# A change to a kernel

A Trainium2 kernel in raw Bass. Each change is traced through the code before it is run; then its result is given, and at the end why.

## The inputs

The reference program's inputs, by name, type and shape:

~~~text
x: float32 [8, 64, 224, 224]
L0_conv_W_id: float32 [64, 64, 3, 3]
L0_conv_b_id: float32 [64]
L0_conv_W_dl: float32 [64, 64]
L0_conv_b_dl: float32 [64]
L0_conv_W_al: float32 [64, 64]
L0_conv_b_al: float32 [64]
L0_conv_W1_low: float32 [4, 64]
L0_conv_W2_low: float32 [64, 4]
L0_conv_W_dh: float32 [192, 192]
L0_conv_b_dh: float32 [192]
L0_conv_W_ah: float32 [192, 192]
L0_conv_b_ah: float32 [192]
L0_conv_W1_high: float32 [12, 192]
L0_conv_W2_high: float32 [192, 12]
L0_conv_W_enc: float32 [64, 256, 3, 3]
L0_conv_b_enc: float32 [64]
~~~

## The kernel

This version passes the check below. Parts that the changes do not touch are left out, as marked.

~~~python
from collections import namedtuple
from contextlib import ExitStack
import numpy as np
import concourse.bass as bass
from concourse import mybir
ALU = mybir.AluOpType
ACT = mybir.ActivationFunctionType
AX = mybir.AxisListType
F32 = mybir.dt.float32
F16 = mybir.dt.float16
B, C, H, W = 8, 64, 224, 224
HW = H * W
G = 32
P = 128
HALF = H // 2
EPS = 1e-5
TAPS = 9
WP = W + 2
R = 8
# ... lines 20 to 26 stand in the diff
NSET = 6
VR = 2 * R
LB = B - 1
CR = 8
NCH = HALF // CR
PER = CR // 2
ER = 8
NE = H // ER
EH = ER + 2
CH = 4
NTILE = W // 4
# ... lines 38 to 42 left out
EN = ER * W // 2
D_EVEN_AT = 6952
# ... lines 45 to 50 left out
SX = CR * W
ROWS = HR * P
DEC_LO = [-0.07576571478927333, -0.02963552764599851, 0.49761866763201545, 0.8037387518059161,
          0.29785779560527736, -0.09921954357684722, -0.012603967262037833, 0.0322231006040427]
DEC_HI = [-0.0322231006040427, -0.012603967262037833, 0.09921954357684722, 0.29785779560527736,
          -0.8037387518059161, 0.49761866763201545, 0.02963552764599851, -0.07576571478927333]
MX = [0, 0, 6, 0, 0, 1, 1, 4, 5, 1, 3, 0, 0, 0, 3, 2]
MY = [0, 1, 0, 5, 2, 0, 2, 0, 0, 6, 0, 4, 6, 3, 5, 2]
NK = len(MX)
NF = 7
SUM_L = float(np.sum(DEC_LO) ** 3)
SUM_H = float(np.sum(DEC_LO) ** 2 * np.sum(DEC_HI))
NG = 2 * NF
NS1 = 2 * H + NG
# ... lines 65 to 71 stand in the diff
    system = np.array([at[m] * g[:, k] for m in range(4) for k in range(3)])
    wanted = np.array([[float(j == m + k) for j in range(NI)] for m in range(4) for k in range(3)])
    b = np.linalg.lstsq(system, wanted, rcond=None)[0]
    b[np.abs(b) < 1e-12] = 0.0
    b[5] /= STEP ** 3
    return b
def constants():
# ... lines 79 to 85 left out
    low, high = circulant(DEC_LO, 4) @ level2, circulant(DEC_HI, 4) @ level2
# ... lines 87 to 90 left out
    moved = np.concatenate([low.T @ basis.T, high.T @ basis.T], axis=1)
    fh = np.concatenate([low.T[:, :HR], moved[:, :NF], high.T[:, :HR], moved[:, NF:], low.T[:, HR:], high.T[:, HR:]], axis=1)
    fw = np.zeros((H, 2, NI, NTILE))
    bt = input_transform()
    for t in range(NTILE):
        for j in range(NI):
            if 0 <= 4 * t - 1 + j < W:
                fw[:, 0, :, t] += low[4 * t - 1 + j][:, None] * bt[:, j]
                fw[:, 1, :, t] += high[4 * t - 1 + j][:, None] * bt[:, j]
# ... lines 100 to 136 left out
def conv_preact(nc, t, out):
    x = t["x"]
    scratch = nc.dram_tensor("row_filtered", (2, HALF, H, P), F32, kind="Internal").ap()
    with ExitStack() as top:
        def sb(stack, name, shape, dt=F32):
            return stack.enter_context(nc.sbuf_tensor(name, shape, dt))
        def sem(stack, name):
            return stack.enter_context(nc.semaphore(name))
        ps = top.enter_context(nc.psum_tensor("ps", [P, 8, 512], F32))
        psum = [ps[:, i, :] for i in range(8)]
        partner = sb(top, "partner", [P, 3, P])
        mv_all = sb(top, "mv_all", [P, LB, 2])
        norm_all = sb(top, "norm_all", [P, B, 2])
        w_max = sb(top, "w_max", [P, 1])
        b_id = sb(top, "b_id", [P, 1])
        big = sb(top, "big", [P, 2 * ROWS])
        early, e_map = big[:, 0:2 * SX], big[:, 2 * SX:2 * ROWS]
        rows = [big[0:HALF, k * ROWS:k * ROWS + ROWS].rearrange("w (r s c) -> w r s c", r=HR, s=2) for k in range(2)]
        pool_of = sb(top, "pool_of", [P, C * W])
        e_max = sb(top, "e_max", [P, 4])
        einv = sb(top, "einv", [P, 1])
        emx = sb(top, "emx", [P, 7])
        unit = sb(top, "unit", [P, 1])
        shift = sb(top, "shift", [P, 4])
        rows_out = [sem(top, f"rows_out{k}") for k in range(2)]
        step_in = [sem(top, f"step_in{k}") for k in range(2)]
        with ExitStack() as mid:
            images, ahead = main(nc, x, t, out, ps, psum, sb, sem, top, pool_of, early, e_map, partner, mv_all, norm_all, w_max, unit)
            shared = [sb(mid, f"shared{k}", [P, NI * 3 * C]) for k in range(2)]
# ... lines 166 to 173 left out
            assert late + 4 * C <= ROWS
            xg = [pool_of[0:HALF, GS * g:GS * g + GS].rearrange("h (a c w) -> h a c w", a=2, c=CG) for g in range(NGR)]
            at = [0]
            def carve(lanes, n, dt, pattern, **sizes):
                v = pool_of[0:lanes, at[0]:at[0] + n]
                at[0] += n
                return (v if dt is F32 else v.bitcast(dt)).rearrange(pattern, **sizes)
            s_in = [carve(HALF, 2 * CH * P, F32, "w (h r e) -> w h r e", h=2, r=CH) for k in range(2)]
            scale_row = carve(P, C, F32, "p c -> p c")
            bias_row = carve(P, 2 * C, F32, "p (s c) -> p s c", s=2)
            halo_hl = carve(HALF, 2 * P, F16, "w (h k e) -> w h k e", h=2, k=2)
            assert at[0] <= 2 * GS
            fw = carve(HALF, 2 * 2 * VW, F16, "w (h b n) -> w h b n", h=2, b=2)
            assert at[0] <= 3 * GS
            s_hl = [carve(HALF, 2 * CH * P, F16, "w (h r k e) -> w h r k e", h=2, r=CH, k=2) for k in range(2)]
            in_second = at[0] - 2 * CH * P
            halo = pool_of[0:HALF, in_second:in_second + 2 * P].rearrange("w (h r e) -> w h r e", h=2, r=1)
            assert in_second + 2 * P <= 3 * GS <= at[0]
            inside = carve(P, 3 * NTILE, F16, "p (a b n) -> p a b n", a=3, b=2)
            spot = at[0]
            assert spot == D_EVEN_AT - 4 * MN and 3 * GS <= spot <= 4 * GS - 7 * C
            ab = carve(P, 4 * MN, F32, "p (k a n) -> p k a n", k=2, a=2)
            d_even = carve(P, 2 * EH * VW, F16, "p (b r s n) -> p b r s n", b=2, r=EH, s=2)
            bw = carve(P, 2 * C, F16, "p (i e) -> p i e", i=4)
            records7 = carve(P, NREC * 6, F32, "p (n k) -> p n k", k=6)
            assert at[0] <= SMALL_AT
# ... lines 200 to 208 left out
            sx = [early[:, SX // 2 * i:SX // 2 * i + SX // 2] for i in range(4)]
# ... lines 210 to 214 left out
            with ExitStack() as pre:
                u_sum = sb(pre, "u_sum", [HALF, 2, NG, C])
                mv = sb(pre, "mv", [HALF, C, 2])
# ... lines 218 to 222 left out
                c3 = {n: placed[n] if n in placed else sb(pre, n, list(t[n].shape)) for n in names}
                first = before_maps(nc, x, t, scratch, psum, sb, sem, rows, rows_out, step_in, xg, pool_of, spot, u_sum, mv, names, c3, partner, fw, halo, s_in,
                                    s_hl, halo_hl, shared, spare, w_max, b_id, scale_row, bias_row, norm_all, u32, b32, even,
                                    inside, e_max, einv, top, d_even, bw, link)
            maps = encoder(nc, x, t, scratch, rows[1], rows_out, step_in, ps, psum, sb, sem, top, weff, u32, b32, bn, b16, shift, inside, e_max, einv, b_id, early,
                           e_map, mv_all, fw, s_in, s_hl, halo_hl, d_even, ab, bw, records7, scale_row, bias_row, ahead, link)
# ... lines 229 to 260 left out
def shifted_rows(engine, v, bias_row):
    bias = bias_row[0:HALF, :, :].rearrange("w s c -> w (s c)").unsqueeze(1)
# ... lines 263 to 266 left out
def before_maps(nc, x, t, scratch, psum, sb, sem, rows, rows_out, step_in, xg, pool_of, spot, u_sum, mv, names, c3, partner, fw, halo, s_in,
# ... lines 268 to 270 left out
    with ExitStack() as s1:
# ... lines 272 to 277 left out
        root = sb(s1, "root", [P, 1])
# ... lines 279 to 288 left out
        diag = shared[1][0:C, 0:2 * C].rearrange("p (k c) -> p k c", k=2)
# ... lines 290 to 362 left out
        after = {"mean": 3, "variance": 9, "project": 15, "weigh": 23, "squeeze": 29, "excite": 33, "bias": 39,
                 "weights0": 45, "weights1": 49, "weights2": 53, "weights3": 57}
        stage_at = {n: s for s, n in after.items()}
        small, low_bank = psum[7], psum[6]
        def sync(sp):
            def load(k):
                wc, g = k // NGR, k % NGR
                for a, b, signal in ((0, 2, pair_in), (2, CG, group_in[0])) if k == 0 else ((0, CG, group_in[g]),):
                    for hc in range(2):
                        src = x[0, g * CG + a:g * CG + b, hc * HALF:hc * HALF + HALF, wc * HALF:wc * HALF + HALF]
                        sp.dma_start(xg[g][:, hc, a:b, :], src.rearrange("c h w -> h c w")).then_inc(signal, 16)
# ... lines 374 to 387 left out
            for s in range(2):
                sp.dma_start(w32[C * s:C * s + C, :, :], t["w_id"]).then_inc(w_in, 16)
# ... lines 390 to 423 left out
            for lane in (0, 32):
                sp.dma_start(b32[lane:lane + 6, :], brow.rearrange("a k y i e -> a (k y) (i e)")).then_inc(b32_in, 16)
# ... lines 426 to 431 left out
        def tensor(pe):
# ... lines 433 to 477 left out
            def bias():
# ... lines 479 to 545 left out
        def scalar(act):
            def excite():
# ... lines 548 to 551 left out
                act.activation(was_low, c3["wa_low"][:, :], ACT.Identity, scale=sg[0:C, 0:1]).then_inc(was_ready, 1)
                act.activation(bs[0:C, 0:1], c3["ba"][0:C, 0:1], ACT.Identity, scale=sg[0:C, 0:1]).then_inc(was_ready, 1)
# ... lines 554 to 558 left out
            def bias():
                act.wait_ge(sum_ready, 6)
                act.wait_ge(brow_zero, 1)
                for j, v in enumerate((-7 / 9, 14 / 9, 2 / 9, 28 / 27)):
                    act.activation(brow[:, 0, :, j, :], s_taps, ACT.Copy, scale=v).then_inc(brow_ready, 1)
                act.wait_ge(e_done, 1)
                for j, kx, v in ((0, 0, -1.0), (3, 2, -64 / 27)):
                    for n in range(2):
                        g = psum[6 + n][0:1, 0:CUT[n + 1] - CUT[n]].rearrange("p (y x e) -> p y x e", x=3, e=C)
                        act.activation(brow[:, 1, 2 * n:2 + n, j, :], g[:, :, kx, :], ACT.Copy, scale=v).then_inc(ends_ready, 1)
# ... lines 569 to 600 left out
        def vector(dve):
# ... lines 602 to 606 left out
            def spread(pairs):
# ... lines 608 to 622 left out
            def mean():
# ... lines 624 to 629 left out
                dve.tensor_tensor(dev[:, 0, :], dev[:, 0, :], mv[:, :, 1], ALU.add).then_inc(dev_ready, 1)
                step(dve.tensor_tensor_reduce(masked[:, 0, :], gm, c3["ident"][:, :], -1.0, 0.0, ALU.mult, ALU.add,
                                              neg_m[:, 0:1]))
            def variance():
# ... lines 634 to 636 left out
                dve.tensor_tensor_reduce(masked[:, 1, :], gvar.rearrange("p g a -> p (g a)"), c3["ident"][:, :],
                                         1.0, 0.0, ALU.mult, ALU.add, lane_var[:, 0:1]).then_inc(var_ready, 1)
            def second_project():
# ... lines 640 to 648 left out
                scale, shift = norm_all[:, 0, 0:1], norm_all[:, 0, 1:2]
# ... lines 650 to 665 left out
            def weigh():
# ... lines 667 to 672 left out
                dve.tensor_tensor(y[:, :], yd[:, :], yb[:, :], ALU.add).then_inc(y_ready, 1)
# ... lines 674 to 683 left out
            def bias():
# ... lines 685 to 771 left out
        def gpsimd(pool):
# ... lines 773 to 776 left out
            pool.tensor_tensor(root[:, :], lane_var[:, :], mhalf[:, :], ALU.pow).then_inc(root_ready, 1)
# ... lines 778 to 795 left out
def encoder(nc, x, t, scratch, rows_last, rows_out, step_in, ps, psum, sb, sem, top, weff, u32, b32, bn, b16, shift, inside, e_max, einv, b_id, early, e_map,
            mv_all,
            fw, s_in, s_hl, halo_hl, d_even, ab, bw, records, scale_row, bias_row, ahead, link):
    cleared, einv_ready, b32_in, act_rows, dve_rows, first_split, emx, _, _, spread_max, sx, stat_in, unit = link
    with ExitStack() as s4:
        d = [d_even, sb(s4, "d_odd", [P, 2, EH, 2, VW], F16)]
# ... lines 802 to 819 left out
        conv_done = sem(top, "conv_done")
# ... lines 821 to 827 left out
        map_done = sem(top, "map_done")
# ... lines 829 to 848 left out
        def part_of(n):
            v = e_map[:, n * EN:(n + 1) * EN] if n < NE else early[:, (n - NE) * EN:(n - NE + 1) * EN]
# ... lines 851 to 856 left out
        def sync(sp):
            def load(u):
                if u == HALF // CH - 1:
                    sp.wait_ge(rows_out[1], 80)
                sp.wait_ge(s_split, u - 3)
                for wc in range(2):
                    sp.dma_start(s_in[u % 2][:, wc, 0:rows_of(u), :].rearrange("w r e -> w (r e)"),
                                 scratch[wc, :, CH * u + 1:CH * u + 1 + rows_of(u), :].rearrange("w r e -> w (r e)"))\
                      .then_inc(step_in[u % 2], 16)
# ... lines 866 to 879 left out
            for u in (4, 5):
                load(u)
# ... lines 882 to 884 left out
            for step in range(NE):
                for i in range(CPS):
                    if i in (1, CPS - 1) and 2 * step + 6 + i // 2 // 3 < NU:
                        load(2 * step + 6 + i // 2 // 3)
                    if step:
                        load_stats(CPS * (step - 1) + 4 + i)
                if step < 3:
                    write(step + 1)
            sp.wait_ge(gen_done, tile_of(NE - 2, ER - 1))
            sp.wait_ge(aggregated, LB)
            ahead.weights_load(sp)
            for k in range(2):
# ... lines 897 to 902 stand in the diff
                if tile in (0, 1, 1 + CH):
                    pe.wait_ge(first_split, 1 + (tile + CH - 1) // CH)
                if tile == 1:
                    pe.wait_ge(act_rows, 5 * C // 2)
                    pe.wait_ge(dve_rows, 3 * C // 2)
                if k >= 3:
# ... lines 909 to 938 left out
            def conv(step, bank, pair):
                n = step % 2
                for place, i in enumerate(pair):
# ... lines 942 to 944 left out
                    for k, (a, b, sw, ky) in enumerate(pieces):
                        if step == 0 and place == 0 and k == 0:
                            pe.wait_ge(cleared, 3)
                            pe.wait_ge(weights_high, PAIRS.index(pair) + 1)
                        if step == 0 and place == 0 and k == 12:
                            pe.wait_ge(weights_low, PAIRS.index(pair) + 1)
# ... lines 951 to 964 left out
            for step in range(NE):
# ... lines 966 to 976 left out
                if step == NE - 1:
                    pe.wait_ge(pads_set, 1)
                    ahead.clear(pe, d[1][:, 0, 2, :, :].rearrange("p s w -> p (s w)"), range(4))
                    ahead.spread_rows(pe)
# ... lines 981 to 983 left out
                if step == NE - 2:
                    pe.wait_ge(aggregated, LB)
                    ahead.partners(pe)
# ... lines 987 to 989 left out
                conv(step, 6, (3, 4)).then_inc(conv_done, 1)
                if step:
                    pe.wait_ge(z_done, step)
                conv(step, 4, (0, 5)).then_inc(conv_done, 1)
            ahead.conv_first(pe)
            pe.wait_ge(ab_done, NE)
            pe.wait_ge(z_done, NE)
            ahead.conv_rest(pe)
        def scalar(act):
# ... lines 999 to 1007 left out
            def put(step):
# ... lines 1009 to 1012 left out
                for k in range(4):
                    ins = act.activation(o[:, k, :], z_of(step)[:, k, :], ACT.Identity, scale=e_max[:, k:k + 1], bias=b_id[:, 0:1])
                ins.then_inc(map_done, 1)
            def scale(step):
# ... lines 1017 to 1024 left out
                for k in (3, 1, 2):
                    ins = act.activation(side[:, k, :], ab[:, k % 2, 1, :], ACT.Identity, scale=2.0 ** k, bias=shift[:, k:k + 1])
                ins.then_inc(scaled, 1)
            def positive(step):
                act.wait_ge(z_done, step + 1)
                act.activation(side_of(step), z_of(step), ACT.Relu, scale=99.0).then_inc(pos_done, 1)
            def copy_second(step):
                act.wait_ge(conv_done, 2 * step + 1)
# ... lines 1033 to 1036 left out
                act.activation(ab[:, 1, :, :], ps[:, 5:7, MN:2 * MN], ACT.Identity, bias=shift[:, 0:1]).then_inc(second_copied, 1)
            def high_weights(g):
                act.activation(of_nodes(weff[0], g), of_nodes(u32, g), ACT.Identity, scale=einv[:, 0:1]).then_inc(weights_high, 1)
            def full_weights(g):
                act.activation(of_nodes(u32, g), of_nodes(u32, g), ACT.Identity, scale=einv[:, 0:1]).then_inc(weights_full, 1)
            def bias():
                act.wait_ge(cleared, 3)
                act.activation(bw[0:6, :, :].rearrange("p i e -> p (i e)"), b32[0:6, :], ACT.Identity, scale=einv[0:6, 0:1])
                act.activation(b16[32:38, :], b32[32:38, :], ACT.Identity, scale=einv[32:38, 0:1])
                act.activation(bn[0:38, :], b32[0:38, :], ACT.Identity, scale=einv[0:38, 0:1]).then_inc(bias_high, 1)
            def inner_bias():
                act.wait_ge(bias_summed, 1)
                for k, v in enumerate((1 / 2, 17 / 6, -13 / 18, 371 / 54)):
                    act.activation(shift[:, k:k + 1], psum[7][:, P:P + 1], ACT.Copy, scale=v * 9 / 14).then_inc(shift_set, 1)
            def between(tile):
                if tile == 2:
                    act.wait_ge(einv_ready, 1)
                if tile == 10:
                    bias()
                if tile in (2, 7, 13):
                    high_weights((2, 7, 13).index(tile))
                if tile in (6, 11, 15):
                    full_weights((6, 11, 15).index(tile))
                if tile in (4, 9):
                    split_hi((4, 9).index(tile) + 2)
# ... lines 1062 to 1064 left out
            for step in range(NE):
                m = (step + 1) % 2
                if step:
                    act.wait_ge(conv_done, 2 * step)
# ... lines 1069 to 1096 left out
                if step == 0:
                    split_hi(5)
                    for k in range(4):
                        act.activation(e_max[:, k:k + 1], emx[:, 6:7], ACT.Copy, scale=0.01 * STEP ** k).then_inc(e_max_set, 1)
                if step == NE - 1:
                    ahead.high(act, 1)
                    scale(step)
                    ahead.full(act, 1)
# ... lines 1105 to 1108 left out
            act.wait_ge(map_done, NE)
        def vector(dve):
# ... lines 1111 to 1115 left out
            def stat(j):
# ... lines 1117 to 1123 left out
                ins = dve.bn_stats(records[:, 2 * (k % CHN) + i, :], sx[k % 4][:, i * NT:i * NT + NT])
# ... lines 1125 to 1129 left out
            def pairs(step):
                dve.wait_ge(second_copied, step + 1)
                dve.tensor_tensor(ab[:, 0, :, :], ps[:, 5:7, 0:MN], ab[:, 1, :, :], ALU.add)
                ins = dve.tensor_tensor(ab[:, 1, :, :], ps[:, 5:7, 0:MN], ab[:, 1, :, :], ALU.subtract)
                ins.then_inc(ab_done, 1)
            def outer(step):
                dve.wait_ge(z_part, step + 1)
                dve.wait_ge(conv_done, 2 * step + 2)
                z = z_of(step)
                dve.tensor_tensor(z[:, 0, :], psum[4][:, 0:MN], z[:, 0, :], ALU.add)
                dve.tensor_tensor(z[:, 3, :], psum[4][:, MN:2 * MN], z[:, 3, :], ALU.add).then_inc(z_done, 1)
            ahead.dummies(dve)
            for k in range(FIRST):
                lo(k, 0, 1 + k)
            for step in range(NE):
                m = (step + 1) % 2
                if step and step + 1 < NE:
                    dve.wait_ge(conv_done, 2 * step)
# ... lines 1148 to 1157 left out
                if step == NE - 1:
                    outer(step - 1)
                    dve.wait_ge(conv_done, 2 * NE - 2)
                    dve.wait_ge(carried, NE - 1)
                    dve.wait_ge(stat_used, NCK)
                    ahead.spread(dve)
                    ahead.pads(dve)
                    ahead.build(dve)
                    ahead.split(dve, 0)
# ... lines 1167 to 1169 left out
                if step == NE - 2:
                    ahead.norms(dve)
# ... lines 1172 to 1175 left out
            ahead.split(dve, 1)
            outer(NE - 1)
        def gpsimd(pool):
# ... lines 1179 to 1195 left out
            def inner(step):
# ... lines 1197 to 1204 left out
                pool.tensor_tensor(z[:, 0, :], ab[:, 0, 0, :], ab[:, 0, 1, :], ALU.add)
                pool.wait_ge(scaled, step + 1)
                for k in (3, 1, 2):
                    ins = pool.tensor_tensor(z[:, k, :], side[:, k, :], ab[:, k % 2, 0, :], ALU.add)
                ins.then_inc(z_part, 1)
            def both_rows(step):
                pool.wait_ge(map_done, step + 1)
                if step % NB in MINIMAL:
                    rows = e_map[:, step * EN:(step + 1) * EN].rearrange("p (g q w) -> p g q w", g=2, q=2)
                    pool.tensor_tensor(rows[:, :, 1, :], rows[:, :, 1, :], rows[:, :, 0, :], ALU.add).then_inc(map_summed, 1)
            def leaky(step):
                pool.wait_ge(pos_done, step + 1)
                pool.tensor_tensor(z_of(step), z_of(step), side_of(step), ALU.add).then_inc(leaky_done, 1)
# ... lines 1218 to 1233 left out
            for step in range(NE):
# ... lines 1235 to 1250 left out
                if step == NE - 2:
                    pool.wait_ge(gen_done, tile_of(NE - 2, ER - 1))
                    pool.wait_ge(stat_used, NCK)
                    pool.wait_ge(leaky_done, step)
                    ahead.edges(pool)
                    ahead.root(pool)
                    ahead.sets(pool)
            inner(NE - 1)
# ... lines 1259 to 1270 stand in the diff
            return tail[:, late[0] - n:late[0]]
        def f16_rows(v, rows):
            return v.bitcast(F16).rearrange("p (r w) -> p r w", r=rows)
        def pooled(at, n):
            return pool_of[:, at:at + n]
        def weights_of(v):
            return v.bitcast(F16).rearrange("p (h s k e) -> p h s k e", h=2, s=NSET, k=3)
        AT_HI0 = D_EVEN_AT
        AT_W0 = AT_HI0 + 3 * HI_N
# ... lines 1280 to 1303 stand in the diff
        small = [SMALL_AT]
        def tiny(n):
            small[0] += n
            assert small[0] <= C * W
            return pool_of[:, small[0] - n:small[0]]
        quad = tiny(8 * LB).rearrange("p (a j k) -> p a j k", a=4, k=2)
        gsum = tiny(2 * LB).rearrange("p (k j) -> p k j", k=2)
        gmean, gvar, half7, root = [tiny(LB) for _ in range(4)]
        dev, dev2 = [tiny(4 * LB).rearrange("p (a j) -> p a j", a=4) for _ in range(2)]
        newt = tiny(2 * LB).rearrange("p (k j) -> p k j", k=2)
        x_in = [sem(top, f"x_in{i}") for i in range(XS)]
        weights_in = sem(top, "weights_in")
# ... lines 1316 to 1326 left out
        sums_split = sem(top, "sums_split")
# ... lines 1328 to 1334 left out
        twice_ready = sem(top, "twice_ready")
        m1_done = sem(top, "m1_done")
        b_seeded = sem(top, "b_seeded")
# ... lines 1338 to 1341 left out
        stored = [sem(top, f"stored{i}") for i in range(2)]
        partners_done = sem(top, "partners_done5")
        chain = sem(top, "chain")
        var_ready = sem(top, "var_ready5")
        root_ready = sem(top, "root_ready5")
        normed = sem(top, "normed")
# ... lines 1348 to 1354 stand in the diff
        def direct(j):
            return divmod(j, len(DIRECT))[0], DIRECT[j % len(DIRECT)]
        def minimal(j):
            return divmod(j, len(MINIMAL))[0], MINIMAL[j % len(MINIMAL)]
        def place_d(j):
            return 2 * j - 1 if j else 0
        def place_w(j):
            return min(2 * j + 2, ND + NW - 1)
        def band_at(k):
            return minimal(k // 2 - 1 + k % 2) if k == ND + NW - 1 or k and k % 2 == 0 else direct((k + 1) // 2)
        def fill_of(i, b):
            if b == TOP:
                return 2 * i if i else 1
            return 2 * i + 3 if i < B - 1 else 2 * B
        def load(sp, k):
            if k >= ND + NW:
                return
            i, b = band_at(k)
            if k >= XS:
                sp.wait_ge(split_done, k - XS + 1)
            for s in (1, 0):
                lo_row, hi_row = 0, RH
                if b == TOP and s == 0:
                    lo_row = 1
                if b == BOTTOM and s == 1:
                    hi_row = RH - 1
                row0 = HALF * s + R * b - 1
                sp.dma_start(xs[k % XS][C * s:C * s + C, lo_row * W:hi_row * W],
                             x[i, :, row0 + lo_row:row0 + hi_row, :].rearrange("c h w -> c (h w)")).then_inc(x_in[k % XS], 16)
        def landed(engine, k):
# ... lines 1385 to 1391 stand in the diff
        def high(act, j):
            i, b = direct(j)
            k = place_d(j)
            landed(act, k)
            if b == TOP:
                act.wait_ge(filled, fill_of(i, b))
            if j >= 2:
                act.wait_ge(g_done, 2 * j - 2)
            act.activation(x_hi[j % 2][:, :, 1:1 + W], xs[k % XS].rearrange("p (r w) -> p r w", w=W), ACT.Identity,
                           scale=norm_all[:, i, 0:1], bias=norm_all[:, i, 1:2]).then_inc(hi_ready, 1)
        def full(act, j):
            i, b = direct(j)
            v = xs[place_d(j) % XS]
            act.activation(v, v, ACT.Identity, scale=norm_all[:, i, 0:1], bias=norm_all[:, i, 1:2]).then_inc(full_ready, 1)
        def split(dve, j):
            i, b = direct(j)
# ... lines 1408 to 1410 left out
            ins = dve.tensor_tensor(x_lo[p][:, :, 1:1 + W], xs[place_d(j) % XS].rearrange("p (r w) -> p r w", w=W),
                                    x_hi[p][:, :, 1:1 + W], ALU.subtract)
            if b == TOP:
# ... lines 1414 to 1416 left out
                ins = dve.memset(x_lo[p][up, 0, :], 0.0)
            ins.then_inc(split_done, 1)
        def seed_direct(act, j, g):
            i, b = direct(j)
            if j:
                act.wait_ge(g_read[g], j)
            act.activation(g_bank[g], e_rows[:, :, b, g, :, :].rearrange("p r q w -> p r (q w)"), ACT.Identity,
                           scale=lane(r_out, i), bias=lane(mean_r, i)).then_inc(g_seeded, 1)
        def first_seed(act):
# ... lines 1426 to 1428 left out
        def pads(dve):
            for p in range(2):
                for buf in (x_hi[p], x_lo[p]):
                    dve.memset(buf[:, :, 0:1], 0.0)
                    dve.memset(buf[:, :, WP - 1:WP], 0.0).then_inc(pads_set, 1)
        def dummies(dve):
            dve.memset(half7, -0.5).then_inc(dummies_set, 1)
        def norms(dve):
# ... lines 1437 to 1445 left out
            step(dve.tensor_reduce(gsum[:, 0, :], quad[:, :, :, 0].rearrange("p a j -> p j a"), AX.X, ALU.add))
# ... lines 1447 to 1451 left out
            step(dve.tensor_tensor(dev[:, :, :], dev2[:, :, :], quad[:, :, :, 1], ALU.add))
            step(dve.tensor_reduce(gsum[:, 1, :], dev[:, :, :].rearrange("p a j -> p j a"), AX.X, ALU.add))
            dve.tensor_scalar(gvar[:, :], gsum[:, 1, :], 0.25, EPS, ALU.mult, ALU.add).then_inc(var_ready, 1)
            dve.wait_ge(root_ready, 1)
            step(dve.tensor_tensor(newt[:, 0, :], root[:, :], root[:, :], ALU.mult))
            step(dve.tensor_tensor(newt[:, 1, :], newt[:, 0, :], gvar[:, :], ALU.mult))
            step(dve.tensor_scalar(newt[:, 0, :], newt[:, 1, :], -0.5, 1.5, ALU.mult, ALU.add))
            step(dve.tensor_tensor(norm_all[:, 1:B, 0], root[:, :], newt[:, 0, :], ALU.mult))
            step(dve.scalar_tensor_tensor(norm_all[:, 1:B, 1], gmean[:, :], -1.0, norm_all[:, 1:B, 0], ALU.mult, ALU.mult))
# ... lines 1461 to 1467 left out
            dve.tensor_scalar(mean_r2, mean_r, 2.0, None, ALU.mult)
            dve.tensor_scalar(v_half, v_one, 0.5, None, ALU.mult)
            dve.tensor_scalar(v_neg, v_one, -0.5, None, ALU.mult)
            dve.wait_ge(weights_in, 48)
            for i in range(B):
                ins = dve.tensor_scalar(diag[:, i, :], ident[0:C, :], r_out[0:C, i:i + 1], None, ALU.mult)
            ins.then_inc(normed, 1)
        def partners(pe):
# ... lines 1476 to 1479 left out
        def spread_rows(pe):
            pe.wait_ge(normed, 1)
            pe.matmul(psum[7][:, 0:B * C], unit[0:C, 0:1].broadcast_to((C, P)), diag.rearrange("p i e -> p (i e)"), start=True, stop=True)\
              .then_inc(rows_spread, 1)
        def spread(dve):
            dve.wait_ge(rows_spread, 1)
            dve.tensor_copy(r_rows.rearrange("p i e -> p (i e)"), psum[7][:, 0:B * C]).then_inc(building, 1)
        def sets(pool):
            count = [0]
            def step(ins):
                count[0] += 1
# ... lines 1491 to 1497 stand in the diff
            step(pool.tensor_tensor(of(4), of(3), of(1), ALU.subtract))
# ... lines 1499 to 1512 stand in the diff
                ins = dve.scalar_tensor_tensor(v[:, s, 1, :], ident, lane(a, i), v[:, s, 1, :], ALU.mult, ALU.add)
            ins.then_inc(building, 1)
            dve.wait_ge(building, n + 2)
            hi, lo = [wt[i % 2][:, k, 3 * h:3 * h + 3, :, :].rearrange("p s k e -> p (s k e)") for k in range(2)]
            w32 = v.rearrange("p s k e -> p (s k e)")
            dve.tensor_copy(hi, w32).then_inc(building, 1)
            dve.wait_ge(building, n + 3)
            dve.tensor_tensor(lo, w32, hi, ALU.subtract).then_inc(building, 1)
            dve.wait_ge(building, n + 4)
            dve.sem_inc(building, 1)
        def build(dve):
            for h in range(2):
                build_part(dve, 0, h)
        def clear(pe, data, banks):
            for k in banks:
                mm = pe.matmul(psum[k][:, 0:NT], data[:, 0:P], data[:, 0:NT], start=True, stop=True)
            mm.then_inc(banks_set, 1)
        def product(pe, i, s, v, rows_of, bank, last):
            for kx in range(3):
                for h, u in ((0, 0), (1, 0), (0, 1)):
                    for r in range(2):
                        lanes = slice(C * r, C * r + C)
                        for k in range(2):
                            mm = pe.matmul(psum[bank + r][C * k:C * k + C, 0:NT], wt[i % 2][lanes, h, s, kx, :],
                                           v[u][lanes, rows_of(k), kx:kx + W], start=False, stop=last and kx == 2 and u == 1, skip_group_check=True)
            return mm
        def row(pe, j, g, ky):
            i, b = direct(j)
            return product(pe, i, ky, (x_hi[j % 2], x_lo[j % 2]), lambda k: slice(4 * k + 2 * g + ky, 4 * k + 2 * g + ky + 2), 2 * g, ky == 2)
        def first_direct(pe, j):
            pe.wait_ge(split_done, place_d(j) + 1)
            pe.wait_ge(g_seeded, 2 * j + 1)
            if direct(j)[1] == TOP:
                pe.wait_ge(building, 10 * direct(j)[0] + 11)
# ... lines 1547 to 1557 left out
        def product_m2(pe, j):
            pe.wait_ge(sums_split, j + 1)
            pe.wait_ge(a_seeded, j + 1)
            sums_product(pe, j, 4, lambda k: slice(12 + 2 * k, 14 + 2 * k)).then_inc(m2_done, 1)
        def product_m1(pe, j):
            pe.wait_ge(twice_ready, j + 1)
            sums_product(pe, j, 3, lambda k: slice(8 + 2 * k, 10 + 2 * k)).then_inc(m1_done, 1)
        def product_m0(pe, j):
            pe.wait_ge(b_seeded, j + 1)
# ... lines 1567 to 1570 left out
        def conv_first(pe):
# ... lines 1572 to 1574 left out
        def conv_rest(pe):
            clear(pe, x_hi[0].rearrange("p r w -> p (r w)"), range(4, 8))
            last_direct(pe, 0)
        def edges(pool):
            pool.memset(xs[0][up, 0:W], 0.0).then_inc(filled, 1)
        def root_of(pool):
            pool.wait_ge(dummies_set, 1)
            pool.wait_ge(var_ready, 1)
            pool.tensor_tensor(root, gvar, half7, ALU.pow).then_inc(root_ready, 1)
        def sync(sp):
            def store(i, b, p):
                for s in range(2):
                    for k in range(2):
                        row0 = HALF * s + R * b + 4 * k
                        sp.dma_start(out[i, :, row0:row0 + 4, :].rearrange("c h w -> c (h w)"),
                                     stage[p][C * k:C * k + C, s, :, :].rearrange("c g n -> c (g n)")).then_inc(stored[p], 16)
            def store_direct(j):
                for g in range(2):
                    sp.wait_ge(g_read[g], j + 1)
                store(*direct(j), 0)
            def store_minimal(j):
# ... lines 1596 to 1609 stand in the diff
        def scalar(act):
            def diffs_high(j):
                i, b = minimal(j)
                act.wait_ge(diffs_ready, j + 1)
                if j:
                    act.wait_ge(odd_done, j)
                act.activation(v_hi[:, 0:R, 1:1 + W], xs[place_w(j) % XS][:, 0:R * W].rearrange("p (r w) -> p r w", w=W), ACT.Identity,
                               scale=norm_all[:, i, 0:1]).then_inc(diffs_hi, 1)
            def sums_high(j):
                i, b = minimal(j)
                act.wait_ge(sums_ready, j + 1)
                if j:
                    act.wait_ge(m1_done, j)
                act.activation(v_hi[:, R:VR, 1:1 + W], sums.rearrange("p (r w) -> p r w", w=W), ACT.Identity,
                               scale=norm_all[:, i, 0:1]).then_inc(sums_hi, 1)
            def double(j):
                i, b = minimal(j)
# ... lines 1627 to 1633 stand in the diff
                if j:
                    act.wait_ge(stored[1], 64 * j)
                act.activation(stage[1][:, :, :, 0:W], a_bank.rearrange("p r (g w) -> p r g w", g=2), ACT.Identity,
                               scale=lane(m_out, i)).then_inc(even_read, 1)
            def read_second(j):
                i, b = direct(j)
                if j:
                    act.wait_ge(stored[0], 64 * j)
                act.wait_ge(g_done, 2 * j + 2)
                act.activation(stage[0][:, :, 1, :], g_bank[1], ACT.Identity, scale=lane(m_out, i)).then_inc(g_read[1], 1)
            def seed_minimal(j):
# ... lines 1645 to 1647 left out
                act.activation(a_bank.rearrange("p r (g w) -> p r g w", g=2), e_rows[:, :, b, :, 0, :], ACT.Identity,
                               scale=lane(r_out, i), bias=lane(mean_r, i)).then_inc(a_seeded, 1)
            act.wait_ge(banks_set, 2)
            for q in range(-1, NW):
                if q >= 0:
                    diffs_high(q)
                if q >= 0 and q + 2 < ND:
                    high(act, q + 2)
                if q >= 0:
                    double(q)
                if q >= 0 and q + 2 < ND:
                    full(act, q + 2)
                if q + 2 < ND:
# ... lines 1661 to 1667 left out
                if q + 1 < ND:
                    read_second(q + 1)
                if q + 2 < ND:
                    seed_direct(act, q + 2, 1)
        def vector(dve):
            def neighbour_sums(j):
                i, b = minimal(j)
                k = place_w(j)
                if j:
                    dve.wait_ge(sums_split, j)
# ... lines 1678 to 1680 left out
                v = xs[k % XS].rearrange("p (r w) -> p r w", w=W)
                odd, even = v[:, 1:R:2, :], v[:, 2:R + 1:2, :]
                half = [sums[:, CH * W * h:CH * W * h + CH * W].rearrange("p (r w) -> p r w", w=W) for h in range(2)]
                dve.scalar_tensor_tensor(half[0], odd, lane(neg_two, i), even, ALU.add, ALU.add)
                dve.tensor_tensor(half[1], even, odd, ALU.subtract).then_inc(sums_ready, 1)
            def differences(j):
                v = xs[place_w(j) % XS]
                dve.wait_ge(sums_ready, j + 1)
                dve.tensor_tensor(v[:, 0:R * W], v[:, 0:R * W], v[:, 2 * W:RH * W], ALU.subtract).then_inc(diffs_ready, 1)
            def sums_low(j):
                i, b = minimal(j)
                dve.wait_ge(sums_hi, j + 1)
                dve.scalar_tensor_tensor(v_lo[:, R:VR, 1:1 + W], sums.rearrange("p (r w) -> p r w", w=W), norm_all[:, i, 0:1],
                                         v_hi[:, R:VR, 1:1 + W], ALU.mult, ALU.subtract).then_inc(sums_split, 1)
            def diffs_low(j):
                i, b = minimal(j)
                dve.wait_ge(diffs_hi, j + 1)
                dve.scalar_tensor_tensor(v_lo[:, 0:R, 1:1 + W], xs[place_w(j) % XS][:, 0:R * W].rearrange("p (r w) -> p r w", w=W),
                                         norm_all[:, i, 0:1], v_hi[:, 0:R, 1:1 + W], ALU.mult, ALU.subtract).then_inc(split_done, 1)
            def read_first(j):
                i, b = direct(j)
                if j:
                    dve.wait_ge(stored[0], 64 * j)
                dve.wait_ge(g_done, 2 * j + 1)
                dve.tensor_scalar(stage[0][:, :, 0, :], g_bank[0], lane(m_out, i), None, ALU.mult).then_inc(g_read[0], 1)
            def seed_odd(j):
                dve.wait_ge(m1_done, j + 1)
# ... lines 1708 to 1719 stand in the diff
            dve.wait_ge(banks_set, 2)
# ... lines 1721 to 1733 stand in the diff
                    split(dve, q + 2)
                if q >= 0:
                    seed_odd(q)
                if q + 1 < NW:
                    differences(q + 1)
                    sums_low(q + 1)
            odd_rows(NW - 1)
        def tensor(pe):
            pe.wait_ge(v_pads_set, 4)
            for q in range(NW):
                j = q + 1
                if j < ND:
                    first_direct(pe, j)
                product_m2(pe, q)
                if j < ND:
                    middle_direct(pe, j)
                product_m1(pe, q)
                if j < ND:
# ... lines 1752 to 1754 left out
        def gpsimd(pool):
# ... lines 1756 to 1758 left out
            def fill_top(i):
                k = place_d(len(DIRECT) * i)
                pool.wait_ge(split_done, k - XS + 1)
                pool.memset(xs[k % XS][up, 0:W], 0.0).then_inc(filled, 1)
            def fill_bottom(i):
                k = place_w(len(MINIMAL) * i + len(MINIMAL) - 1)
                pool.wait_ge(split_done, k - XS + 1)
                pool.tensor_copy(xs[k % XS][dn, (RH - 1) * W:RH * W], mean[dn, i:i + 1].broadcast_to((C, W))).then_inc(filled, 1)
            for i in range(B):
                if i + 1 < B:
                    fill_top(i + 1)
# ... lines 1770 to 1776 stand in the diff
    from concourse.bass_utils import run_bass_kernel_spmd
    a = {k.replace("L0_conv_", ""): np.asarray(v) for k, v in inputs.items()}
    r1 = C // 16
    def columns(low, high):
        m = np.zeros((96, 3), np.float32)
        m[:C, 0], m[:, 1], m[:, 2] = low, high[:96], high[96:]
        return m
    enc = a["W_enc"].transpose(1, 2, 3, 0).reshape(4 * C, TAPS * C)
    arrays = dict(
        constants(),
        x=a["x"],
        w_id=a["W_id"].transpose(1, 2, 3, 0).reshape(C, TAPS, C),
# ... lines 1789 to 1807 left out
    out = nc.dram_tensor("out", (B, C, H, W), F32, kind="ExternalOutput").ap()
# ... lines 1809 to 1811 left out
~~~

## The check

Each version is built for the chip and then run in the instruction-level simulator with its race detector on. The run must end, and the outputs must be finite and agree with the reference within bounds. A version can fail by a data race, a semaphore race, a deadlock, NaN or inf, wrong values, a read of memory that it has not written, or a refusal by the build. The simulator fills memory that was never written with NaN and refuses most reads of bytes that still belong to an earlier tile.

## Change 1, to the kernel above

~~~diff
--- before.py
+++ after.py
@@ -20,7 +20,7 @@
 NB = HALF // R
 RH = R + 2
 NT = 2 * W
-XS = 3
+XS = 4
 NREC = HALF // 2
 MINIMAL = (2, 4, 6, 8, 10, 12, 13)
 DIRECT = tuple(b for b in range(NB) if b not in MINIMAL)
@@ -65,7 +65,7 @@
 SUBBAND = [1, 2, 3]
 Programs = namedtuple("Programs", "sync tensor scalar vector gpsimd")
 Link = namedtuple("Link", "cleared einv_ready b32_in act_rows dve_rows first_split emx emax_part emax_all spread_max sx stat_in unit")
-Ahead = namedtuple("Ahead", "load weights_load dummies pads norms spread build normed high full split edges root partners sets spread_rows clear first_seed conv_first conv_rest")
+Ahead = namedtuple("Ahead", "load weights_load dummies pads norms spread build normed high full split edges root partners sets keep first_kept spread_rows clear first_seed conv_first conv_rest")
 def input_transform():
     at = np.array([[p ** k for p in NODES] + [1.0 if k == 3 else 0.0] for k in range(4)])
     g = np.array([[p ** k for k in range(3)] for p in NODES] + [[0.0, 0.0, 1.0]])
@@ -897,6 +897,9 @@
                 ahead.load(sp, k)
             sp.wait_ge(conv_done, 2 * NE)
             ahead.load(sp, 2)
+            ahead.first_kept(sp)
+            sp.wait_ge(map_done, NE)
+            ahead.load(sp, 3)
         def tensor(pe):
             def gen(tile, lhs):
                 k = tile if tile < FIRST else (tile - FIRST) % ER
@@ -1259,12 +1262,14 @@
             leaky(NE - 1)
             both_rows(NE - 2)
             both_rows(NE - 1)
+            pool.wait_ge(conv_done, 2 * NE)
+            ahead.keep(pool)
         return Programs(sync, tensor, scalar, vector, gpsimd)
 def main(nc, x, t, out, ps, psum, sb, sem, top, pool_of, early, e_map, partner, mv_all, norm_all, w_max, unit):
     HI_N, V_N = RH * WP // 2, VR * WP // 2
     SET_N, TMP_N = NSET * 3 * C, NSET * 3 * C // 2
     with ExitStack() as s5:
-        tail = sb(s5, "tail", [P, RH * W + 4 * NT * 2 + V_N + SET_N + TMP_N])
+        tail = sb(s5, "tail", [P, RH * W + 4 * NT * 2 + V_N + SET_N + SET_N // 2])
         late = [0]
         def carve(n):
             late[0] += n
@@ -1280,24 +1285,24 @@
         AT_R = AT_W0 + SET_N
         AT_S = AT_R + B * C
         assert AT_S + 2 * CH * W <= SMALL_AT - NREC * 6
-        xs = [pooled(0, RH * W), pooled(RH * W, RH * W), carve(RH * W)]
-        base = pooled(2 * RH * W, SET_N).rearrange("p (s k e) -> p s k e", s=NSET, k=3)
-        twice = pooled(2 * RH * W + SET_N, 4 * W).rearrange("p (r n) -> p r n", r=2)
-        assert 2 * RH * W + SET_N + 4 * W <= D_EVEN_AT
+        xs = [pooled(0, RH * W), pooled(RH * W, RH * W), carve(RH * W), pooled(2 * RH * W, RH * W)]
+        assert 3 * RH * W <= D_EVEN_AT
         x_hi = [f16_rows(pooled(AT_HI0, HI_N), RH), f16_rows(pooled(AT_HI0 + 2 * HI_N, HI_N), RH)]
-        x_lo = [f16_rows(pooled(AT_HI0 + HI_N, HI_N), RH), f16_rows(early[:, RH * W:RH * W + HI_N], RH)]
+        x_lo = [f16_rows(pooled(AT_HI0 + HI_N, HI_N), RH), f16_rows(early[:, V_N:V_N + HI_N], RH)]
         sums = pooled(AT_S, 2 * CH * W)
-        first_made = sums[:, 0:TMP_N].rearrange("p (s k e) -> p s k e", s=NSET // 2, k=3)
+        made = sums[:, 0:TMP_N].rearrange("p (s k e) -> p s k e", s=NSET // 2, k=3)
         lanes_of = pooled(SMALL_AT - NREC * 6, C + 10 * B)
         ident = lanes_of[:, 0:C]
         inv, m_out, r_out, v_one, v_half, v_neg, neg_two, mean, mean_r, mean_r2 = [lanes_of[:, C + B * k:C + B * k + B] for k in range(10)]
-        diag = early[0:C, RH * W:RH * W + B * C].rearrange("p (i e) -> p i e", i=B)
+        diag = early[0:C, V_N:V_N + B * C].rearrange("p (i e) -> p i e", i=B)
         r_rows = pooled(AT_R, B * C).rearrange("p (i e) -> p i e", i=B)
         v_hi = f16_rows(early[:, 0:V_N], VR)
         stage = [carve(4 * NT).rearrange("p (s g n) -> p s g n", s=2, g=2) for k in range(2)]
         v_lo = f16_rows(carve(V_N), VR)
         wt = [weights_of(pooled(AT_W0, SET_N)), weights_of(carve(SET_N))]
-        made = carve(TMP_N).rearrange("p (s k e) -> p s k e", s=NSET // 2, k=3)
+        base = [v.rearrange("p (s k e) -> p s k e", s=NSET // 2, k=3) for v in (early[:, V_N + HI_N:V_N + HI_N + TMP_N], carve(TMP_N))]
+        early_base = xs[3][:, 0:TMP_N].rearrange("p (s k e) -> p s k e", s=NSET // 2, k=3)
+        twice = stage[1][:, :, :, W:NT]
         e_rows = e_map[:, 0:NE * EN].rearrange("p (r b g q w) -> p r b g q w", r=2, b=NB, g=2, q=2)
         g_bank = [ps[:, 2 * g:2 * g + 2, 0:NT] for g in range(2)]
         a_bank, b_bank = ps[:, 4:6, 0:NT], ps[:, 6:8, 0:NT]
@@ -1348,7 +1353,7 @@
         sets_made = sem(top, "sets_made")
         rows_spread = sem(top, "rows_spread")
         building = sem(top, "building")
-        built = sem(top, "built")
+        kept = sem(top, "kept")
         TOP, BOTTOM = 0, NB - 1
         up, dn = slice(0, C), slice(C, P)
         ND, NW = B * len(DIRECT), B * len(MINIMAL)
@@ -1385,7 +1390,7 @@
             engine.wait_ge(x_in[k % XS], 32 * (k // XS) + 32)
         def weights_load(sp):
             for s in range(2):
-                sp.dma_start(base[C * s:C * s + C, 0:3, :, :].rearrange("p s k e -> p (s k) e"), t["w_id"]).then_inc(weights_in, 16)
+                sp.dma_start(base[0][C * s:C * s + C, :, :, :].rearrange("p s k e -> p (s k) e"), t["w_id"]).then_inc(weights_in, 16)
             sp.dma_start(ident, t["ident"]).then_inc(weights_in, 16)
         def lane(v, i):
             return v[:, i:i + 1]
@@ -1491,7 +1496,7 @@
                 ins.then_inc(sets_made, 1)
                 pool.wait_ge(sets_made, count[0])
             def of(s):
-                return base[:, s, :, :].rearrange("p k e -> p (k e)")
+                return (base[0], early_base)[s // 3][:, s % 3, :, :].rearrange("p k e -> p (k e)")
             pool.wait_ge(weights_in, 48)
             step(pool.tensor_scalar(of(5), of(2), -1.0, None, ALU.mult))
             step(pool.tensor_tensor(of(3), of(0), of(2), ALU.add))
@@ -1499,14 +1504,21 @@
             step(pool.tensor_tensor(of(3), of(3), of(1), ALU.add))
             step(pool.tensor_scalar(of(4), of(4), 0.5, None, ALU.mult))
             step(pool.tensor_scalar(of(3), of(3), 0.5, None, ALU.mult))
+        def keep(pool):
+            pool.tensor_copy(base[1].rearrange("p s k e -> p (s k e)"), early_base.rearrange("p s k e -> p (s k e)")).then_inc(kept, 1)
+        def first_kept(sp):
+            sp.wait_ge(kept, 1)
+            sp.wait_ge(building, 11)
         def build_part(dve, i, h):
             n = 10 * i + 1 + 5 * h
-            v = made if i else first_made
+            v = made
             flat = v.rearrange("p s k e -> p (s k) e")
             if i == 0 and h == 0:
                 dve.wait_ge(sets_made, 6)
+            if i == 1 and h == 1:
+                dve.wait_ge(kept, 1)
             dve.wait_ge(building, n)
-            dve.tensor_tensor(flat, base[:, 3 * h:3 * h + 3, :, :].rearrange("p s k e -> p (s k) e"),
+            dve.tensor_tensor(flat, (base[h] if i or h == 0 else early_base).rearrange("p s k e -> p (s k) e"),
                               r_rows[:, i, :].unsqueeze(1).broadcast_to((P, 9, C)), ALU.mult).then_inc(building, 1)
             dve.wait_ge(building, n + 1)
             for s, a in (((1, v_one),), ((0, v_half), (1, v_neg)))[h]:
@@ -1596,14 +1608,14 @@
                 sp.wait_ge(even_read, j + 1)
                 sp.wait_ge(odd_read, 2 * j + 2)
                 store(*minimal(j), 1)
-            load(sp, 3)
-            load(sp, 4)
+            load(sp, XS)
+            load(sp, XS + 1)
             for q in range(NW):
                 store_direct(q)
                 if q:
                     store_minimal(q - 1)
-                load(sp, 2 * q + 5)
-                load(sp, 2 * q + 6)
+                load(sp, 2 * q + XS + 2)
+                load(sp, 2 * q + XS + 3)
             store_minimal(NW - 1)
             for p in range(2):
                 sp.wait_ge(stored[p], 64 * ND)
@@ -1627,7 +1639,8 @@
                 act.wait_ge(m2_done, j + 1)
                 if j:
                     act.wait_ge(b_seeded, j)
-                act.activation(twice, a_bank, ACT.Identity, scale=-2.0, bias=lane(mean_r2, i)).then_inc(twice_ready, 1)
+                    act.wait_ge(stored[1], 64 * j)
+                act.activation(twice, a_bank.rearrange("p r (g w) -> p r g w", g=2), ACT.Identity, scale=-2.0, bias=lane(mean_r2, i)).then_inc(twice_ready, 1)
             def even_rows(j):
                 i, b = minimal(j)
                 act.wait_ge(even_done, j + 1)
@@ -1708,12 +1721,11 @@
                 dve.wait_ge(twice_ready, j + 1)
                 if j:
                     dve.wait_ge(odd_read, 2 * j)
-                dve.tensor_tensor(b_bank, a_bank, twice, ALU.add).then_inc(b_seeded, 1)
+                dve.tensor_tensor(b_bank.rearrange("p r (g w) -> p r g w", g=2), a_bank.rearrange("p r (g w) -> p r g w", g=2), twice, ALU.add).then_inc(b_seeded, 1)
             def odd_rows(j):
                 i, b = minimal(j)
                 dve.wait_ge(odd_done, j + 1)
-                if j:
-                    dve.wait_ge(stored[1], 64 * j)
+                dve.wait_ge(b_seeded, j + 1)
                 for r in range(2):
                     dve.scalar_tensor_tensor(stage[1][:, r, :, W:NT], b_bank[:, r, :].rearrange("p (g w) -> p g w", g=2), lane(m_out, i),
                                              e_rows[:, r, b, :, 1, :], ALU.mult, ALU.add).then_inc(odd_read, 1)
@@ -1721,13 +1733,14 @@
             for q in range(-1, NW):
                 if q > 0:
                     odd_rows(q - 1)
+                i, b = direct(q + 1) if q + 1 < ND else (B, 0)
+                if i + 1 < B and b in DIRECT[2:4]:
+                    dve.wait_ge(sums_split, q + 1)
+                    build_part(dve, i + 1, DIRECT.index(b) - 2)
                 if q + 1 < NW:
                     neighbour_sums(q + 1)
                 if q >= 0:
                     diffs_low(q)
-                i, b = direct(q + 1) if q + 1 < ND else (B, 0)
-                if i + 1 < B and b in DIRECT[2:4]:
-                    build_part(dve, i + 1, DIRECT.index(b) - 2)
                 if q + 1 < ND:
                     read_first(q + 1)
                 if q >= 0 and q + 2 < ND:
@@ -1770,7 +1783,7 @@
                 fill_bottom(i)
         ahead = Ahead(load=load, weights_load=weights_load, dummies=dummies, pads=pads, norms=norms, spread=spread, build=build,
                       normed=lambda act: act.wait_ge(normed, 1), high=high, full=full, split=split, edges=edges, root=root_of, partners=partners,
-                      sets=sets, spread_rows=spread_rows, clear=clear, first_seed=first_seed, conv_first=conv_first, conv_rest=conv_rest)
+                      sets=sets, keep=keep, first_kept=first_kept, spread_rows=spread_rows, clear=clear, first_seed=first_seed, conv_first=conv_first, conv_rest=conv_rest)
         return Programs(sync, tensor, scalar, vector, gpsimd), ahead
 def kernel(**inputs):
     import concourse.bacc as bacc
~~~

### Trace

1. Hunks in order.
- `XS` goes from 3 to 4, so there are four `xs` slots and four `x_in` semaphores.
- `Ahead` gains `keep` and `first_kept`.
- The encoder's sync adds `first_kept`, a wait on `map_done`, and `load(sp, 3)`.
- The encoder's pool adds a wait on `conv_done` and `keep`.
- The tail's last term is now `SET_N // 2`. `xs[3]` takes pool_of. `x_lo[1]` and `diag` move within `early`. `base` becomes two halves plus `early_base`. `twice` moves into `stage[1]`. `made` moves into `sums`.
- Semaphore `built` becomes `kept`.
- `weights_load`, `of` and `build_part` follow the new base.
- Main's sync load indices are written with XS.
- `double` gains a wait on `stored[1]`, `odd_rows` swaps one wait for another, and `seed_odd` changes views.
- `build_part` in the vector loop moves ahead of `neighbour_sums`.

2. Space. RH*W = 2240, V_N = 1808, HI_N = 1130, SET_N = 1152, TMP_N = 576. The tail was 2240 + 3584 + 1808 + 1152 + 576 = 9360 and stays so. Its carves are xs[2] 2240, two stages 3584, v_lo 1808, wt[1] 1152 and base[1] 576, again 9360. `xs[3]` is pool words 4480..6720, under 6952. `early` has 2*SX = 3584 words: v_hi 0..1808, x_lo[1] 1808..2938, base[0] 2938..3514. All fit and are disjoint.

3. Does `weights_load` into early 2938..3514 hit live statistics? `sx[3]` is early 2688..3584. Sync passes `sp.wait_ge(aggregated, LB)` first, and aggregation follows all `bn_stats`. That line closes it. `diag` at 1808..2320 lies in sx[2] and is written in `norms`, which works from the aggregated values.

4. Do encoder maps live in early above 1792? `part_of` gives 896-word slots. The bodies of `z_of` and `side_of` are left out. In the earlier version pads of x_lo[1] were written at 2240 onward before `outer(NE - 1)`, so a last map in slot 2 or 3 would have destroyed them. The last live slots are therefore inferred to be 0 and 1, ending at 1792, below the new start 1808. `diag` is read by `spread_rows`, and DVE's `spread` waits `rows_spread` before `pads` touches the same words.

5. Pool words 4480..5056 (`early_base`). With s_in 2048, rows 192, halo_hl 256 and fw 1344, s_hl[0] is 3840..4864 and s_hl[1] 4864..5888. `sets` is called after `pool.wait_ge(gen_done, tile_of(NE - 2, ER - 1))`, the same count that released these words to the old weights DMA. The writes are of(5), of(3), of(4), each chained by `sets_made`. `of` maps s = 0..2 to base[0], which is filled under `weights_in` 48, and 3..5 to early_base. Every read has its writer.

6. `keep` copies early_base to base[1], tail words 8784..9360. The tail shares space with encoder buffers such as `d_odd`. Pool has passed `both_rows(NE - 1)`, which waits `map_done` NE, and `conv_done` 2*NE. Convolutions and map outputs are finished. The copy is SBUF to SBUF, legal on GpSimd. Each Q7 core copies only its own partitions, so the Trainium skill's GPSIMD page warning about partitions another core wrote does not bite, and `sets_made` was waited as well.

7. Can load(3) overwrite early_base too soon? Building counts: spread gives 1; part h=0 (n=1) goes 2, 3, 4, 5, then sem_inc 6; h=1 (n=6) ends at 11. `sp.wait_ge(building, 11)` covers DVE's read in build(0,1), and `kept` covers pool's copy. xs[3] also covers `inside` and ab up to 6720; `sp.wait_ge(map_done, NE)` comes after inner, scale and leaky of the last step. The uses of `inside` are left out. No cycle appears: keep and build(0) need only weights_load and earlier loads, issued before. build(1,1) reads base[1] after `dve.wait_ge(kept, 1)`.

8. Ring of four. Load(4) waits split_done 1 and load(5) waits 2. In trip q, load(2q+6) waits 2q+3, which is diffs_low(q), and load(2q+7) waits 2q+4, which is split(q+2). Before, loads 2q+5 and 2q+6 waited on the same numbers. At q=0: 3 and 4. At q=27: 57 and 58. At q=55: indices 116 and 117 return at `k >= ND + NW`. Band k+4 reuses x_in[k%4] only after band k was split, hence landed, so increments of the two loads never mix. Fills use the same XS formula: fill_top(1) has k=13, waits 10, and writes slot 1. fill_bottom(7) has k=111, waits 108. The load skips the filled rows.

9. `twice` is stage[1][:, :, :, W:NT], shape P×2×2×224, matching both bank views. double(j) overwrites odd rows that store_minimal(j-1) reads. Its new wait `stored[1], 64 * j` equals four DMAs of 16 per band. seed_odd(j-1) is covered by `b_seeded, j`. seed_odd has one PSUM input and one SBUF input, which the Trainium skill's PSUM page permits.

10. odd_rows(j) lost its stored wait. It now waits `b_seeded, j + 1`; that followed `twice_ready` j+1, which followed stored 64*j. It also orders the overwrite after seed_odd's read of `twice`. For j=0 the tail is free, since m2_done follows the encoder's convolutions.

11. Does the new ACT wait deadlock? store_minimal(j-1) needs even_read j, odd_read 2j and store_direct(j). The odd rows come at DVE trip j's start and need odd_done j only. read_first(j) and read_second(j) are in trip j-1. Sync's preceding loads need split(j+1), also trip j-1. even_rows(j-1) is called in left-out lines, yet a_bank cannot be reseeded for j before it. None needs double(j). At j=1: even_read 1, odd_read 2, all earlier.

12. `made` inside `sums`. DIRECT is 0,1,3,5,7,9,11, so builds for image i+1 fall at q = 7i+1 and 7i+2. `dve.wait_ge(sums_split, q + 1)` says sums_low(q) is complete, which had waited sums_hi q+1, so both readers of sums are done. That wait was met by trip q-1's own instruction. build_part ends with `building, n + 4`, so its last read of made is complete before neighbour_sums(q+1) writes. Had build stayed after neighbour_sums, live sums would be lost; the move prevents it.

13. wt reuse. At q=7i+1, odd_rows(7i) has waited odd_done 7i+1 and read_first(7i+1) has waited its g_done, so PE is past every product of image i-1. The building counts are unchanged, so PE's waits keep their meaning. No printed line still uses `built`.

14. Weighing. No fault was found. The riskiest new access is double(j) writing `twice` over the stage that a store DMA reads; `act.wait_ge(stored[1], 64 * j)` closes it. Next is load(3) over early_base, closed by `first_kept`. Residual doubt sits in left-out lines on early slots and `inside`. The forecast is a pass.

Verdict before the run: it passes the check (chance of passing: 87 in 100).

### Result

The version passed the check. It also gave the right result on a Trainium2 chip.

## Why change 1 passed

A near version failed with a data race:

~~~text
RaceCondition: Single-core race (core 0)
READ(d_odd) without proper synchronization with prior op WRITE(tail) which is Pool instruction #336, but this READ is only synchronized with Pool instructions through #330.
Prior Instruction I-41283 :  PL TensorScalarPtr wait:S[sets_made]>=5 out=[dt.float32@tail_set+8784:[[9360, 128], [1, 192]]] in=[dt.float32@tail_set+8784:[[9360, 128], [1, 192]], 0.5] op0=AluOpType.mult reverse0=False op1=AluOpType.bypass reverse1=False apply_transpose=False is_tensor_scalar_addr=False is_scalar_tensor_tensor=False is_tensor_tensor_scan=False negate_second_output=False  update:S[sets_made]++1
[cut]
~~~

From that version to this one (the hunks that bear on the fault; 3 others are left out):

~~~diff
--- before.py
+++ after.py
@@ -898,4 +898,5 @@
             sp.wait_ge(conv_done, 2 * NE)
             ahead.load(sp, 2)
+            ahead.first_kept(sp)
             sp.wait_ge(map_done, NE)
             ahead.load(sp, 3)
@@ -1262,4 +1263,6 @@
             both_rows(NE - 2)
             both_rows(NE - 1)
+            pool.wait_ge(conv_done, 2 * NE)
+            ahead.keep(pool)
         return Programs(sync, tensor, scalar, vector, gpsimd)
 def main(nc, x, t, out, ps, psum, sb, sem, top, pool_of, early, e_map, partner, mv_all, norm_all, w_max, unit):
@@ -1299,4 +1302,5 @@
         wt = [weights_of(pooled(AT_W0, SET_N)), weights_of(carve(SET_N))]
         base = [v.rearrange("p (s k e) -> p s k e", s=NSET // 2, k=3) for v in (early[:, V_N + HI_N:V_N + HI_N + TMP_N], carve(TMP_N))]
+        early_base = xs[3][:, 0:TMP_N].rearrange("p (s k e) -> p s k e", s=NSET // 2, k=3)
         twice = stage[1][:, :, :, W:NT]
         e_rows = e_map[:, 0:NE * EN].rearrange("p (r b g q w) -> p r b g q w", r=2, b=NB, g=2, q=2)
@@ -1493,5 +1497,5 @@
                 pool.wait_ge(sets_made, count[0])
             def of(s):
-                return base[s // 3][:, s % 3, :, :].rearrange("p k e -> p (k e)")
+                return (base[0], early_base)[s // 3][:, s % 3, :, :].rearrange("p k e -> p (k e)")
             pool.wait_ge(weights_in, 48)
             step(pool.tensor_scalar(of(5), of(2), -1.0, None, ALU.mult))
@@ -1501,4 +1505,9 @@
             step(pool.tensor_scalar(of(4), of(4), 0.5, None, ALU.mult))
             step(pool.tensor_scalar(of(3), of(3), 0.5, None, ALU.mult))
+        def keep(pool):
+            pool.tensor_copy(base[1].rearrange("p s k e -> p (s k e)"), early_base.rearrange("p s k e -> p (s k e)")).then_inc(kept, 1)
+        def first_kept(sp):
+            sp.wait_ge(kept, 1)
+            sp.wait_ge(building, 11)
         def build_part(dve, i, h):
             n = 10 * i + 1 + 5 * h
@@ -1507,6 +1516,8 @@
             if i == 0 and h == 0:
                 dve.wait_ge(sets_made, 6)
+            if i == 1 and h == 1:
+                dve.wait_ge(kept, 1)
             dve.wait_ge(building, n)
-            dve.tensor_tensor(flat, base[h].rearrange("p s k e -> p (s k) e"),
+            dve.tensor_tensor(flat, (base[h] if i or h == 0 else early_base).rearrange("p s k e -> p (s k) e"),
                               r_rows[:, i, :].unsqueeze(1).broadcast_to((P, 9, C)), ALU.mult).then_inc(building, 1)
             dve.wait_ge(building, n + 1)
~~~

The code's rule: `tail` is carved from space the encoder's `d_odd` still uses, so nothing may be written there until the last reads of `d_odd` are ordered before it. `base[1]` is tail words 8784 to 9360, and step NE - 1 = 27 convolves the odd buffer.

The near version's `of(s)` wrote `base[s // 3]`, so `sets`, called at step NE - 2, wrote those words early. Its message names a Pool write at `tail_set+8784`, 192 wide, multiplied by 0.5 after `sets_made` 5: the sixth step, on `of(3)`. It names a `d_odd` read but no reader; likely a matmul of the last convolution.

Here `of` sends sets 3 to 5 to `early_base`, pool words 4480 to 5056. Only `keep` writes `base[1]`, after `pool.wait_ge(conv_done, 2 * NE)`. Image 0 reads `early_base`; image 1's second half waits `kept`. `first_kept` holds `load(3)` off `early_base` until the copy and `building` 11 are done.

The trace in hindsight. Step 6 decided it, with step 5: `keep` touches the tail only after the convolutions.
Step 11 is false in "need odd_done j only". odd_rows(j-1) also waits `b_seeded` j, which seed_odd(j-1) on DVE meets in trip j-1 before it, so no cycle follows.
Steps 3 (aggregation), 4 (early slots, inferred), 7 (`inside`) and 11 (`even_rows` calls) rested on left-out lines. The pass settles these doubts for the simulator; the correct chip run shows a right result there, not each ordering.

To carry over. When a buffer moves into space shared with an earlier phase, find its first writer and check that it waits for that phase's last reader; if it runs early, check the staging place, the copy and the reuse of the staging place.
